# A change to a kernel

A Trainium2 kernel in Tile. Each change is traced through the code before it is run; then its result is given, and at the end why.

## The inputs

From the reference program:

~~~python
kernel_name = 'mk_metaformer_d4_conv_nchw128_50a030'
~~~

The reference program's inputs, by name, type and shape:

~~~text
x: float32 [4, 128, 64, 64]
L0_conv_w_reduce: float32 [32, 128]
L0_conv_b_reduce: float32 [32]
L0_conv_w_span: float32 [392, 32]
L0_conv_b_span: float32 [392]
L0_ffn_W: float32 [128, 128]
L0_ffn_V: float32 [128, 128]
L0_ffn_gamma: float32 [128]
L0_ffn_beta: float32 [128]
L1_conv_w_off: float32 [18, 128, 3, 3]
L1_conv_b_off: float32 [18]
L1_conv_w_mod: float32 [9, 128, 3, 3]
L1_conv_b_mod: float32 [9]
L1_conv_weight: float32 [128, 128, 3, 3]
L1_conv_bias: float32 [128]
L1_ffn_gate_w: float32 [64, 128]
L1_ffn_gate_b: float32 [64]
L1_ffn_weight1: float32 [64, 129, 512]
L1_ffn_weight2: float32 [64, 513, 128]
L2_conv_reweight: float32 [124, 128, 3, 3]
L2_conv_conv_w: float32 [4, 128, 3, 3]
L2_ffn_gate_w: float32 [64, 128]
L2_ffn_gate_b: float32 [64]
L2_ffn_weight1: float32 [64, 129, 512]
L2_ffn_weight2: float32 [64, 513, 128]
L3_conv_w_qkv: float32 [384, 128]
L3_conv_w_out: float32 [128, 128]
L3_conv_b_out: float32 [128]
L3_ffn_router_w: float32 [128, 8]
L3_ffn_router_b: float32 [8]
L3_ffn_expert_w: float32 [8, 128, 128]
L3_ffn_expert_b: float32 [8, 128]
~~~

## The kernel

This version passes the check below. Parts that the changes do not touch are left out, as marked.

~~~python
from contextlib import ExitStack
from functools import partial
import concourse.bass as bass
import concourse.tile as tile
from concourse import mybir
from concourse.masks import make_identity
from concourse._compat import with_exitstack
F32 = mybir.dt.float32
BF16 = mybir.dt.bfloat16
I32 = mybir.dt.int32
U32 = mybir.dt.uint32
AF = mybir.ActivationFunctionType
ALU = mybir.AluOpType
AX = mybir.AxisListType
PSUM = bass.MemoryType.PSUM
ENG = mybir.EngineType
ORDERED = {ENG.PE, ENG.Activation, ENG.DVE, ENG.Pool}
P = 128
B, H, W = 4, 64, 64
N = H * W
CH = 512
NCH = N // CH
ROWS = CH // W
NT = N // P
class Net:
    def __init__(self, tc, ins, out, const, xs):
# ... lines 27 to 29 left out
        self.ident = const.tile([P, P], F32, name="ident")
        make_identity(nc, self.ident)
        self.cent = const.tile([P, P], F32, name="cent")
        nc.vector.tensor_scalar_add(self.cent, self.ident, -1.0 / P)
        self.ewin = const.tile([P, 63], F32, name="ewin")
        nc.vector.memset(self.ewin, 0.0)
        nc.vector.memset(self.ewin[:, 31:32], 1.0 / P)
        self.eps = {}
        for e in (1e-5, 1e-6):
            t = const.tile([P, 1], F32, name=f"eps{len(self.eps)}")
            nc.vector.memset(t, e)
            self.eps[e] = t
    def row_of_ones(self, n, j):
        return self.ident[0:n, j : j + 1].to_broadcast([n, P])
    def chunk(self, b, c):
        return self.xs[:, b, c * CH : (c + 1) * CH]
    def layernorm(self, batches, eps, dst, sb, ps, banks=2, deep=1):
        self.centred(batches, eps, dst, sb, ps, banks, deep)()
    def centred(self, batches, eps, dst, sb, ps, banks=2, deep=1):
# ... lines 49 to 51 left out
        pv = ps.tile([P, CH], F32, name="ln_var", tag="pv", bufs=deep)
        squares = []
        for j, (b, c) in enumerate(todo):
            pd = ps.tile([P, CH], F32, name="ln_d", tag="pd", bufs=banks)
# ... lines 56 to 58 left out
            sq = sb.tile([P, CH], F32, name="ln_sq", tag="ln_sq", bufs=4)
            nc.scalar.activation(sq, pd, AF.Square)
            squares.append(sq)
            if j % 4 == 3:
                r = j // 4
                for q in range(4):
                    nc.tensor.matmul(
                        pv[32 * q : 32 * q + 32],
                        self.ewin[:, 31 - r : 63 - r],
                        squares[j - 3 + q],
                        start=r == 0,
                        stop=j == n - 1,
                    )
        rstd = sb.tile([P, CH], F32, name="ln_rstd", tag="ln_rstd", bufs=deep)
        nc.scalar.activation(rstd, pv, AF.Sqrt, bias=self.eps[eps])
        nc.vector.reciprocal(rstd, rstd)
        def scaled():
            for j, (b, c) in enumerate(todo):
                rows = slice(32 * (j % 4), 32 * (j % 4) + 32)
                own = 32 * (j % 4) + j // 4
                pb = ps.tile([P, CH], F32, name="ln_r", tag="pd", bufs=banks)
                nc.tensor.matmul(
                    pb,
                    self.ident[rows, own : own + 1].to_broadcast([32, P]),
                    rstd[rows],
                    start=True,
                    stop=True,
                )
                d = dst(b, c)
                nc.vector.tensor_mul(d, d, as_shape(pb, d))
        return scaled
    def normed(self, b, eps, dst, sb, bank):
        nc = self.nc
        pv = bank("pv")
        squares = []
        def variances(r):
            for q in range(4):
                nc.tensor.matmul(
                    pv[32 * q : 32 * q + 32],
                    self.ewin[:, 31 - r : 63 - r],
                    squares[4 * r + q],
                    start=r == 0,
                    stop=r == 1,
                )
        for c in range(NCH):
            pd = bank()
            nc.tensor.matmul(pd, self.cent, self.chunk(b, c), start=True, stop=True)
            d = dst(c)
            nc.vector.tensor_copy(d, as_shape(pd, d))
            sq = sb.tile([P, CH], F32, name="ln_sq", tag="ln_sq", bufs=6)
            nc.scalar.activation(as_shape(sq, d), d, AF.Square)
            squares.append(sq)
            if c == 5:
                variances(0)
            yield
        variances(1)
        rstd = sb.tile([P, CH], F32, name="ln_rstd", tag="ln_rstd")
        nc.scalar.activation(rstd, pv, AF.Sqrt, bias=self.eps[eps])
        nc.vector.reciprocal(rstd, rstd)
        yield
        for c in range(NCH):
            rows = slice(32 * (c % 4), 32 * (c % 4) + 32)
            own = 32 * (c % 4) + c // 4
            pb = bank()
            nc.tensor.matmul(
                pb, self.ident[rows, own : own + 1].to_broadcast([32, P]), rstd[rows], start=True, stop=True
            )
            d = dst(c)
            nc.vector.tensor_mul(d, d, as_shape(pb, d))
            if c % 2:
                yield
def as_shape(t, like):
    return t.rearrange("p (r w) -> p r w", w=like.shape[2]) if len(like.shape) == 3 else t
def padded_pair(net, pool, pad, name):
    side = H + 2 * pad
    out = []
    for i in range(2):
        t = pool.tile([P, side, side], F32, name=f"{name}{i}", bufs=1)
        net.nc.gpsimd.memset(t, 0.0)
        out.append(t)
    return out
def involution(net):
    tc, nc, ins = net.tc, net.nc, net.ins
    K, DIL, PAD, CR = 7, 2, 6, 32
    SIDE = H + 2 * PAD
    TAPS, BLOCKS = 4, 4
    UNITS = 2 * K
    BAND = 16
    SEEN = BAND + 2 * PAD
    SPAN = BAND * W
    EXTRA = DIL * (TAPS - 1)
    with ExitStack() as ctx:
        dram = ctx.enter_context(tc.tile_pool(name="inv_dram", bufs=1, space=bass.MemoryType.DRAM))
        image = dram.tile([B, P, SIDE * SIDE + EXTRA], F32, name="inv_image")
        reds = dram.tile([B, P, N], F32, name="inv_reds")
        held = ctx.enter_context(tc.tile_pool(name="inv_in", bufs=2))
        wspan = held.tile([P, UNITS * BLOCKS * TAPS * 2], F32, name="wspan", bufs=1)
        bias = held.tile([P, UNITS, BLOCKS], F32, name="bspan", bufs=1)
        def load(band):
            b, r = divmod(band, H // BAND)
            seen = held.tile([P, BLOCKS, SEEN * SIDE], F32, name="inv_seen", tag="inv_seen")
            red = held.tile([P, SPAN], F32, name="inv_red", tag="inv_red")
# ... lines 161 to 170 left out
        with tc.tile_pool(name="inv_a", bufs=2) as sb, tc.tile_pool(name="inv_a_ps", bufs=2, space=PSUM) as ps:
            wred = sb.tile([P, TAPS, CR], F32, name="wred", bufs=1)
            bred = sb.tile([P, 1], F32, name="bred", bufs=1)
# ... lines 174 to 176 left out
            zero = sb.tile([P, PAD * SIDE + EXTRA], F32, name="inv_zero", bufs=1)
# ... lines 178 to 181 left out
            rows = [
                [sb.tile([P, ROWS, SIDE], F32, name=f"inv_rows{i}_{c}", bufs=1) for c in range(NCH)]
# ... lines 184 to 195 left out
            def inside(b, c):
                return rows[b % 2][c][:, :, PAD : PAD + W]
            second = net.centred([0], 1e-6, inside, sb, ps, 4, 2)
            for b in range(B):
# ... lines 200 to 202 left out
                for c in range(NCH):
# ... lines 204 to 208 left out
                    pr = ps.tile([P, CH], F32, name="inv_pr", tag="pr")
# ... lines 210 to 216 left out
                    rd = sb.tile([P, CH], F32, name="inv_rd", tag="inv_rd")
# ... lines 218 to 221 left out
        sb = ctx.enter_context(tc.tile_pool(name="inv", bufs=2))
        ps = ctx.enter_context(tc.tile_pool(name="inv_ps", bufs=1, space=PSUM))
        wtap = sb.tile([P, UNITS * BLOCKS * TAPS * 2, 16], F32, name="wtap", bufs=1)
        nc.vector.tensor_copy(wtap, wspan.unsqueeze(2).to_broadcast(list(wtap.shape)))
        wtap = wtap.rearrange("p (u n m) c -> p u n (m c)", u=UNITS, n=BLOCKS)
        fold = sb.tile([P, CR], F32, name="inv_fold", bufs=1)
# ... lines 228 to 230 left out
        def make(unit, seen, red, n):
# ... lines 232 to 234 left out
            for blk in (2 * n, 2 * n + 1):
                pk = ps.tile([P, 2, CH], F32, name="inv_pk", tag="pk", bufs=3)
# ... lines 237 to 248 left out
                prod = sb.tile([P, 2, CH], F32, name="inv_prod", tag="inv_prod", bufs=8)
                of = prod[0:m].rearrange("p h (r x) -> p (h r) x", x=W)
                by = bias[0:m, unit, blk : blk + 1]
                if blk == 1:
                    nc.scalar.activation(prod[0:m], pk[0:m], AF.Identity, bias=by)
                    nc.gpsimd.tensor_mul(of, view, of)
                else:
                    nc.vector.scalar_tensor_tensor(
                        out=of,
# ... lines 258 to 262 left out
                    )
                prods.append(prod)
            return prods
        def add(unit, po, prods, h):
            m = P - CR * (unit % 2)
            for blk, prod in enumerate(prods):
                nc.tensor.matmul(
                    po[CR * blk : CR * (blk + 1), h, :],
                    fold[0:m],
                    prod[0:m, h, :],
                    start=unit == 0,
                    stop=unit == UNITS - 1,
                )
        with tc.manual_schedule(engines=ORDERED):
            before = None
            for band in range(B * H // BAND):
                b, r = divmod(band, H // BAND)
                seen, red = loaded.pop(0)
                po = ps.tile([P, 2, CH], F32, name="inv_out", tag="out")
                for unit in range(UNITS):
# ... lines 283 to 291 left out
                if band + 2 < B * H // BAND:
                    loaded.append(load(band + 2))
            for h in range(2):
                add(*before[0:3], h)
            nc.vector.tensor_add(before[3], before[3], before[1].rearrange("p h t -> p (h t)"))
def recurrence(net):
    tc, nc, ins = net.tc, net.nc, net.ins
    LEN, WARM, MOST, BLK = 32, 20, 1.05, 2
    SEGS = N // LEN
    PAIR = B // 2
    PART = CH // LEN
    with (
        tc.tile_pool(name="rnn", bufs=1) as sb,
        tc.tile_pool(name="rnn_y", bufs=3) as yp,
        tc.tile_pool(name="rnn_ps", bufs=2, space=PSUM) as ps,
    ):
        w = sb.tile([P, P], F32, name="rnn_w")
        nc.sync.dma_start(w, ins["L0_ffn_W"])
        wt = sb.tile([P, P], F32, name="rnn_wt")
        nc.sync.dma_start(wt, ins["L0_ffn_Wt"])
        vt = sb.tile([P, P], F32, name="rnn_vt")
        nc.sync.dma_start(vt, ins["L0_ffn_Vt"])
        gb = sb.tile([P, 2], F32, name="rnn_gb")
        nc.sync.dma_start(gb[:, 0:1], ins["L0_ffn_gamma"])
        nc.sync.dma_start(gb[:, 1:2], ins["L0_ffn_beta"])
        xn = sb.tile([P, LEN, B, SEGS], F32, name="rnn_xn")
        ends = [sb.tile([P, PAIR, SEGS + 1], F32, name=f"rnn_ends{g}") for g in range(2)]
        for e in ends:
            nc.gpsimd.memset(e, 0.0)
        stats = sb.tile([P, LEN, nc.vector.BN_STATS_DIM], F32, name="rnn_stats")
        mv = sb.tile([P, nc.vector.BN_AGGR_DIM], F32, name="rnn_mv")
        scale = sb.tile([P, 1], F32, name="rnn_scale")
        shift = sb.tile([P, 1], F32, name="rnn_shift")
        norm = sb.tile([P, 1], F32, name="rnn_norm")
        beyond = sb.tile([1, 2], F32, name="rnn_beyond")
        flag = sb.tile([1, 1], I32, name="rnn_flag")
        def bank(tag="pd"):
            return ps.tile([P, CH], F32, name=f"rnn_{tag}", tag=tag, bufs={"pd": 3, "pv": 1}[tag])
        def statistics(t):
            pw = bank()
            nc.tensor.matmul(pw, wt, xn[:, t].rearrange("p b s -> p (b s)"), start=True, stop=True)
            nc.vector.bn_stats(stats[:, t, :], pw)
        with tc.manual_schedule(engines=ORDERED):
            pt = bank()
            nc.tensor.matmul(pt[:, 0:P], vt, vt, start=True, stop=True)
            nc.vector.tensor_reduce(norm, pt[:, 0:P], AX.X, ALU.add, apply_absolute_value=True)
            parts = [
                net.normed(
                    b, 1e-5, lambda c, b=b: xn[:, :, b, c * PART : (c + 1) * PART].rearrange("p t s -> p s t"), sb, bank
                )
                for b in range(B)
            ]
            for _ in range(NCH + 1):
                next(parts[0])
            pt = bank()
            nc.tensor.transpose(pt[0:1, 0:P], norm, net.ident)
            nc.vector.tensor_reduce(beyond[:, 0:1], pt[0:1, 0:P], AX.X, ALU.max)
            nc.vector.tensor_scalar(beyond[:, 1:2], beyond[:, 0:1], MOST, None, op0=ALU.is_gt)
            nc.vector.tensor_copy(flag, beyond[:, 1:2])
            for b in range(1, B):
                for n in range(NCH):
                    next(parts[b])
                    if n % 2:
                        next(parts[b - 1], None)
                next(parts[b])
            for _ in parts[B - 1]:
                pass
            for t in range(LEN):
                statistics(t)
            nc.vector.bn_aggr(mv, stats.rearrange("p j s -> p (j s)"))
            nc.scalar.activation(scale, mv[:, 1:2], AF.Sqrt, bias=net.eps[1e-5])
            nc.vector.reciprocal(scale, scale)
            nc.vector.tensor_mul(scale, scale, gb[:, 0:1])
            nc.vector.tensor_scalar_mul(w, w, scale)
            pt = bank()
            nc.tensor.transpose(pt[:, 0:P], w, net.ident)
            nc.vector.tensor_copy(wt, pt[:, 0:P])
            nc.vector.tensor_mul(shift, mv[:, 0:1], scale)
            nc.vector.tensor_sub(shift, gb[:, 1:2], shift)
        sums = net.xs.rearrange("p b (s t) -> p t b s", t=LEN)
        def inputs(t, g):
            py = ps.tile([P, BLK, PAIR, SEGS], F32, name=f"rnn_py{g}", tag=f"py{g}", bufs=2)
            nc.tensor.matmul(
                py, wt, xn[:, t : t + BLK, g * PAIR : (g + 1) * PAIR, :], start=True, stop=True
            )
            return py
        def sweep(first, add, starts):
            last = list(starts)
            py = [inputs(first, g) for g in range(2)]
            for t0 in range(first, LEN, BLK):
                ys = [
                    yp.tile([P, BLK, PAIR, SEGS], F32, name=f"rnn_y{g}", tag=f"y{g}") for g in range(2)
                ]
                after = [None, None]
                for i in range(BLK):
                    for g in range(2):
                        if last[g] is not None:
                            nc.tensor.matmul(
                                py[g][:, i], vt, last[g], start=False, stop=True, skip_group_check=True
                            )
                        end = t0 + i == LEN - 1 and not add
                        last[g] = ends[g][:, :, 1 : SEGS + 1] if end else ys[g][:, i]
                        nc.scalar.activation(last[g], py[g][:, i], AF.Sigmoid, bias=shift)
                        if i == 0 and t0 + BLK < LEN:
                            after[g] = inputs(t0 + BLK, g)
                for g in range(2):
# ... lines 398 to 401 left out
        def begin():
            return [e[:, :, 0:SEGS] for e in ends]
        with tc.manual_schedule(engines=ORDERED):
            sweep(LEN - WARM, False, (None, None))
        with tc.If(nc.values_load(flag[0:1, 0:1], min_val=0, max_val=1) > 0):
            with tc.For_i(0, SEGS - 1, 1):
                sweep(0, False, begin())
        with tc.manual_schedule(engines=ORDERED):
            sweep(0, True, begin())
def deformable(net):
    tc, nc, ins = net.tc, net.nc, net.ins
    KK, PAD = 9, 1
    SIDE = H + 2
    NO = 3 * KK
    Q4 = 4
    BANKS = {"pt": 3, "out": 2, "pd": 1, "pv": 1}
    GATHERED = 16
    with ExitStack() as ctx:
        dram = ctx.enter_context(tc.tile_pool(name="dcn_dram", bufs=1, space=bass.MemoryType.DRAM))
        tables = [dram.tile([SIDE, SIDE, 4, P], F32, name=f"dcn_table{b}") for b in range(B)]
        one = ctx.enter_context(tc.tile_pool(name="dcn", bufs=1))
        sb = ctx.enter_context(tc.tile_pool(name="dcn_s", bufs=2))
        ps = ctx.enter_context(tc.tile_pool(name="dcn_ps", bufs=2, space=PSUM))
        woff = one.tile([P, KK, 32], F32, name="dcn_woff")
# ... lines 426 to 428 left out
        boff = one.tile([P, 1], F32, name="dcn_boff")
# ... lines 430 to 433 left out
        wk = one.tile([P, KK, P], F32, name="dcn_wk")
        nc.sync.dma_start(wk, ins["L1_conv_weight"])
        bias = one.tile([P, 1], F32, name="dcn_bias")
        nc.sync.dma_start(bias, ins["L1_conv_bias"])
        zero = one.tile([SIDE, P], F32, name="dcn_zero")
        nc.vector.memset(zero, 0.0)
        grids = []
        for axis in range(2):
            grid = one.tile([P, NT, KK], I32, name=f"dcn_grid{axis}")
# ... lines 443 to 449 left out
            t = one.tile([P, NT, KK], F32, name=f"dcn_at{axis}")
# ... lines 451 to 453 left out
        def new(name, dtype=F32):
            kept = 2 if name == "idx" or name[0] == "w" else 1
            return sb.tile([P, NT, KK], dtype, name=f"dcn_{name}", tag=f"dcn_{name}", bufs=kept)
        made = {}
        def plan(b):
            xp = pads[b % 2]
            def bank(tag="pd" if b else "pt"):
                return ps.tile([P, CH], F32, name=f"dcn_{tag}", tag=tag, bufs=BANKS[tag])
            def inside(c):
                return xp[:, PAD + c * ROWS : PAD + (c + 1) * ROWS, PAD : PAD + W]
# ... lines 464 to 470 left out
            squares = []
            def variances(r):
                for q in range(4):
                    nc.tensor.matmul(
                        pv[32 * q : 32 * q + 32],
                        net.ewin[:, 31 - r : 63 - r],
                        squares[4 * r + q],
                        start=r == 0,
                        stop=r == 1,
                    )
            for c in range(NCH):
# ... lines 482 to 489 left out
                sq = sb.tile([P, CH], F32, name="ln_sq", tag="ln_sq", bufs=4)
# ... lines 491 to 495 left out
            rstd = sb.tile([P, CH], F32, name="ln_rstd", tag="ln_rstd", bufs=1)
# ... lines 497 to 513 left out
            for c2 in range(NCH // 2):
                xt = sb.tile([W, 2 * ROWS, P], F32, name="dcn_xt", tag="dcn_xt")
# ... lines 516 to 530 left out
            off = sb.tile([P, NT, NO], F32, name="dcn_off", tag="dcn_off", bufs=1)
            for c4 in range(NCH // Q4):
# ... lines 533 to 546 left out
                om = sb.tile([P, CH], F32, name="dcn_om", tag="dcn_om", bufs=1)
# ... lines 548 to 598 left out
        def taken(m, two):
            rows, idx, wq, j, k = m
            gs = []
            for i in two:
                g = sb.tile([P, 4 * P], F32, name="dcn_g", tag="g", bufs=GATHERED)
# ... lines 604 to 610 left out
            def weight(q, i):
                return wq[q][:, j + i, k : k + 1]
            ones, sums = [], []
            for i, g in zip(two, gs):
                s = sb.tile([P, P], F32, name="dcn_one", tag="one", bufs=10)
# ... lines 616 to 624 left out
            for i, g in zip(two, gs):
                s = sb.tile([P, P], F32, name="dcn_sum", tag="sum", bufs=10)
# ... lines 627 to 636 left out
        def joined(pt, two, ones, sums):
            for i, one_, s in zip(two, ones, sums):
                out = pt[:, i * P : (i + 1) * P]
                nc.tensor.matmul(out, one_, net.ident, start=i == 0, stop=False)
                nc.tensor.matmul(out, s, net.ident, start=False, stop=i == 3)
        parts = ps.tile([P, 2, P], F32, name="dcn_part", bufs=1)
        with tc.manual_schedule(engines=ORDERED):
# ... lines 644 to 648 left out
            def at(lag, do, *args):
                later.setdefault(n + lag, []).append(partial(do, *args))
            def turn_back(k, pt, po, b, c):
                st = sb.tile([P, CH], F32, name="dcn_st", tag="st")
                nc.scalar.copy(st, pt)
                at(2, convolve, k, st, po, b, c)
            def convolve(k, st, po, b, c):
                nc.tensor.matmul(po, wk[:, k, :], st, start=k == 0, stop=k == KK - 1)
                if k == KK - 1:
                    at(2, finish, b, c, po)
            def finish(b, c, po):
                xo = net.chunk(b, c)
                nc.vector.scalar_tensor_tensor(out=xo, in0=po, scalar=bias, in1=xo, op0=ALU.add, op1=ALU.add)
            def step():
                nonlocal n
                n += 1
                for do in later.pop(n, ()):
                    do()
                next(side, None)
            for b in range(B):
# ... lines 669 to 672 left out
                for c in range(NCH):
                    po = ps.tile([P, CH], F32, name="dcn_out", tag="out", bufs=BANKS["out"])
                    for k in range(KK):
                        pt = ps.tile([P, CH], F32, name="dcn_pt", tag="pt", bufs=BANKS["pt"])
# ... lines 677 to 684 left out
def expert_choice(net, layer):
    tc, nc, ins = net.tc, net.nc, net.ins
    E, D, HID = 64, P, 512
    NH = HID // P
    EG = 4
    GROUPS = E // EG
    CG = P // EG
    PAIRS = B // 2
    EARLY, LATE = 3, 2
    GONE = -3.0e38
    w1, w2 = ins[f"L{layer}_ffn_weight1"], ins[f"L{layer}_ffn_weight2"]
    with ExitStack() as ctx:
        keep = ctx.enter_context(tc.tile_pool(name="moe", bufs=1))
        early = ctx.enter_context(tc.tile_pool(name="moe_w", bufs=EARLY))
        gate = keep.tile([D, E], F32, name="moe_gate")
        nc.sync.dma_start(gate, ins[f"L{layer}_ffn_gate_w"])
        gbias = keep.tile([P, 1], F32, name="moe_gbias")
        b2 = keep.tile([P, D], F32, name="moe_b2")
# ... lines 703 to 705 left out
        b1 = keep.tile([E, HID], F32, name="moe_b1")
        nc.sync.dma_start(b1, w1[:, D, :])
        b1t = keep.tile([P, NH, E], F32, name="moe_b1t")
        pooled = keep.tile([P, E, CG], F32, name="moe_pooled")
        nc.gpsimd.memset(pooled, 0.0)
        acts = [keep.tile([P, NH, EG, CG], F32, name=f"moe_act{i}") for i in range(2)]
        for t in acts:
            nc.gpsimd.memset(t, 0.0)
        FROM = E - EG
        back = keep.tile([P, PAIRS, FROM + P], F32, name="moe_back")
# ... lines 716 to 719 left out
        chosen = [keep.tile([P, N], F32, name=f"moe_chosen{i}") for i in range(PAIRS)]
        totals = [keep.tile([P, 1], F32, name=f"moe_total{i}") for i in range(PAIRS)]
        cgate = keep.tile([D, E], F32, name="moe_cgate")
        def load(g):
            wp = early if g % (EARLY + LATE) < EARLY else late
            e0 = g * EG
            t1 = wp.tile([D, EG, HID], F32, name="moe_w1", tag="w1")
            nc.sync.dma_start(t1, w1[e0 : e0 + EG, 0:D, :].rearrange("e d h -> d e h"))
            t2 = wp.tile([P, EG, NH * D], F32, name="moe_w2", tag="w2")
            nc.sync.dma_start(t2, w2[e0 : e0 + EG, 0:HID, :].rearrange("e (p i) o -> p e (i o)", i=NH))
            return t1, t2
        weights = [load(g) for g in range(EARLY)]
        with (
            tc.tile_pool(name="moe_a", bufs=2) as sb,
            tc.tile_pool(name="moe_a_ps", bufs=3, space=PSUM) as ps,
            tc.manual_schedule(engines=ORDERED),
        ):
            def bank(tag, name):
                return ps.tile([P, CH], F32, name=f"moe_{name}", tag=tag, bufs=3 if tag in "ab" else 1)
            stats = {}
            def stat(p, j):
                if j == 0:
                    stats[p] = (bank("pv", "pv"), [])
                pv, squares = stats[p]
                pd = bank("a", "pd")
                nc.tensor.matmul(pd, net.cent, net.chunk(2 * p + j // NCH, j % NCH), start=True, stop=True)
                sq = sb.tile([P, CH], F32, name="moe_sq", tag="moe_sq", bufs=6)
                nc.scalar.activation(sq, pd, AF.Square)
                squares.append(sq)
                if j % 4 == 1 and j > 4:
                    variances(p, j // 4 - 1)
            def variances(p, r):
                pv, squares = stats[p]
                for q in range(4):
                    nc.tensor.matmul(
                        pv[32 * q : 32 * q + 32],
                        net.ewin[:, 31 - r : 63 - r],
                        squares[4 * r + q],
                        start=r == 0,
                        stop=r == 3,
                    )
            rstds, turned = {}, {}
            def scales(p):
                variances(p, 3)
                rstd = sb.tile([P, CH], F32, name="moe_rstd", tag="moe_rstd")
                nc.scalar.activation(rstd, stats[p][0], AF.Sqrt, bias=net.eps[1e-5])
                rstds[p] = rstd
            def inverted(p):
                nc.vector.reciprocal(rstds[p], rstds[p])
            def turn_scales(p):
                pt = bank("a", "pr")
                for k in range(4):
                    nc.tensor.transpose(pt[:, k * P : (k + 1) * P], rstds[p][:, k * P : (k + 1) * P], net.ident)
                turned[p] = sb.tile([P, 2, NCH, 4], F32, name="moe_turned", tag="moe_turned")
                nc.vector.tensor_copy(
                    turned[p].rearrange("p i (a q) k -> p k q (i a)", q=4),
                    pt.rearrange("p (k q r) -> p k q r", q=4, r=32)[:, :, :, 0:4],
                )
# ... lines 778 to 799 left out
            def largest(p):
                top = sb.tile([P, 8], F32, name="moe_top", tag="moe_top")
                nc.vector.max(out=top, in_=chosen[p])
                neg = sb.tile([P, 1], F32, name="moe_neg", tag="moe_neg")
                nc.vector.tensor_scalar_mul(neg, top[:, 0:1], -1.0)
                tops[p] = (top, neg)
            def exponentials(p):
                exps[p] = sb.tile([P, N], F32, name="moe_exp", tag="moe_exp", bufs=1)
                nc.scalar.activation(exps[p], chosen[p], AF.Exp, bias=tops[p][1], accum_out=totals[p])
            def choose(p):
                lg = chosen[p]
                nc.vector.match_replace(out=lg, in_to_replace=tops[p][0], in_values=lg, imm_value=GONE)
                nc.vector.reciprocal(totals[p], totals[p])
                nc.vector.scalar_tensor_tensor(
                    out=lg, in0=lg, scalar=GONE, in1=exps[p], op0=ALU.is_equal, op1=ALU.mult
                )
                diags[p] = sb.tile([P, P], F32, name="moe_diag", tag="moe_diag")
                nc.vector.tensor_scalar_mul(diags[p], net.ident, totals[p])
            accs = {}
            def pool(p, t, on_scalar):
# ... lines 820 to 826 left out
                tt = sb.tile([P, 3, P], F32, name="moe_tt", tag="moe_tt", bufs=3)
# ... lines 828 to 840 left out
            def gather(p, t, tt):
                for i in range(2):
                    half = slice(i * E, (i + 1) * E)
                    nc.tensor.matmul(
                        accs[p][:, half],
                        tt[:, 1 + i, :],
                        tt[:, 0, half],
                        start=t == 0 and i == 0,
                        stop=t == NT - 1 and i == 1,
                    )
            def centre(p):
                raw = sb.tile([P, 2 * E], F32, name="moe_raw", tag="moe_raw")
                nc.scalar.copy(raw, accs[p])
                pc = bank("a", "pc")[:, 0 : 2 * E]
                nc.tensor.matmul(pc, net.cent, raw, start=True, stop=True)
                nc.vector.tensor_copy(
                    pooled[:, :, 2 * p : 2 * p + 2], pc.rearrange("p (i e) -> p e i", e=E)
                )
# ... lines 859 to 905 left out
        ob = ctx.enter_context(tc.tile_pool(name="moe_out", bufs=1))
        ots = [ob.tile([P, D], F32, name=f"moe_ot{i}") for i in range(PAIRS)]
        with (
            tc.tile_pool(name="moe_b", bufs=2) as sb,
            tc.tile_pool(name="moe_b_ps", bufs=2, space=PSUM) as ps,
            tc.tile_pool(name="moe_w_b", bufs=LATE) as late,
            tc.manual_schedule(engines=ORDERED),
        ):
            def first(g):
                e0 = g * EG
                t1, t2 = weights.pop(0) if weights else load(g)
                ph = ps.tile([P, HID], F32, name="moe_ph", tag="ph")
                for j in range(EG):
                    nc.tensor.matmul(
                        ph[j * CG : (j + 1) * CG], pooled[:, e0 + j, :], t1[:, j, :], start=True, stop=True
                    )
                hs = sb.tile([P, HID], F32, name="moe_hs", tag="hs")
                nc.scalar.copy(hs, ph)
                return hs, t2
            def turn(g, hs):
                e0 = g * EG
                pt = ps.tile([P, NH, EG, CG], F32, name="moe_pt2", tag="pt2")
                for i in range(NH):
                    nc.tensor.transpose(pt[:, i].rearrange("p j k -> p (j k)"), hs[:, i:HID:NH], net.ident)
                hid = sb.tile([P, NH, EG, B], F32, name="moe_hid", tag="hid")
# ... lines 931 to 938 left out
            def second(g, act, t2):
                po = ps.tile([P, D], F32, name="moe_po", tag="po")
# ... lines 941 to 949 left out
                out = sb.tile([P, D], F32, name="moe_outs", tag="outs", bufs=3)
                nc.vector.tensor_copy(out, po)
                return out
            handed = ps.tile([P, PAIRS, D], F32, name="moe_handed", tag="handed", bufs=1)
            def hand(g, out):
                for p in range(PAIRS):
                    nc.tensor.matmul(
                        handed[:, p, :],
                        back[:, p, FROM - EG * g : FROM - EG * g + P],
                        out,
                        start=g == 0 and p == 0,
                        stop=g == GROUPS - 1 and p == PAIRS - 1,
                    )
# ... lines 963 to 975 left out
        with tc.tile_pool(name="moe_c_ps", bufs=8, space=PSUM) as ps:
            for p in range(PAIRS):
                for c in range(NCH):
                    for i in range(2):
                        py = ps.tile([P, CH], F32, name="moe_py", tag="py")
# ... lines 981 to 986 left out
def convolution(net):
    tc, nc, ins = net.tc, net.nc, net.ins
    KK, PAD, CLIPPED = 9, 1, 124
    with tc.tile_pool(name="conv", bufs=2) as sb, tc.tile_pool(name="conv_ps", bufs=2, space=PSUM) as ps:
        wk = sb.tile([P, KK, P], F32, name="conv_w", bufs=1)
# ... lines 992 to 997 left out
        def bank(tag="pd"):
            return ps.tile([P, CH], F32, name=f"conv_{tag}", tag=tag, bufs={"pd": 4, "po": 3, "pv": 1}[tag])
        def clipped(b):
            def inside(c):
                return pads[b % 2][:, PAD + c * ROWS : PAD + (c + 1) * ROWS, PAD : PAD + W]
            for n, _ in enumerate(net.normed(b, 1e-6, inside, sb, bank)):
                if n > NCH:
                    c2 = n - NCH - 1
                    for c in (2 * c2, 2 * c2 + 1):
                        nc.vector.tensor_scalar(inside(c), inside(c), -1.0, 1.0, op0=ALU.max, op1=ALU.min)
                yield
        with tc.manual_schedule(engines=ORDERED):
# ... lines 1010 to 1026 left out
def attention(net):
    tc, nc, ins = net.tc, net.nc, net.ins
    HEADS, DH = 4, 32
    SCALE = DH ** (-0.5)
    QT = CH // P
    NG = B * NCH
    LEAD = 6
    with ExitStack() as ctx:
        dram = ctx.enter_context(tc.tile_pool(name="att_dram", bufs=1, space=bass.MemoryType.DRAM))
        waiting = [dram.tile([P, N], F32, name=f"att_waiting{b}") for b in range(B)]
        one = ctx.enter_context(tc.tile_pool(name="att", bufs=1))
        wo = one.tile([P, P], F32, name="att_wo")
        nc.sync.dma_start(wo, ins["L3_conv_w_out"])
        bo = one.tile([P, 1], F32, name="att_bo")
        nc.sync.dma_start(bo, ins["L3_conv_b_out"])
        ones_b = one.tile([P, P], BF16, name="att_ones_b")
        nc.vector.memset(ones_b, 1.0)
        ones_f = one.tile([P, DH], F32, name="att_ones_f")
        nc.vector.memset(ones_f, 1.0)
        ident_b = one.tile([P, P], BF16, name="att_ident_b")
        nc.vector.tensor_copy(ident_b, net.ident)
        parts = one.tile([P, QT, P], BF16, name="att_parts")
        nc.vector.memset(parts, 0.0)
        cw = one.tile([P, 3 * P], F32, name="att_cw")
        with tc.tile_pool(name="att_w", bufs=1) as wp, tc.tile_pool(name="att_w_ps", bufs=1, space=PSUM) as ps:
            wqkv = wp.tile([P, 3 * P], F32, name="att_wqkv")
            nc.sync.dma_start(wqkv, ins["L3_conv_w_qkv"])
            pw = ps.tile([P, CH], F32, name="att_pw")
            nc.tensor.matmul(pw[:, 0 : 3 * P], net.cent, wqkv, start=True, stop=True)
            nc.vector.tensor_copy(cw, pw[:, 0 : 3 * P])
        sb = ctx.enter_context(tc.tile_pool(name="att_s", bufs=2))
        ps = ctx.enter_context(tc.tile_pool(name="att_ps", bufs=1, space=PSUM))
        def bank(tag, dtype=F32):
            return ps.tile([P, CH], dtype, name=f"att_{tag}", tag=tag, bufs={"sc": 3}.get(tag, 1))
        def banks():
            return ps.tile([P, 2, CH], F32, name="att_mx", tag="mx", bufs=2)
        def new_query():
            return sb.tile([P, CH], F32, name="att_q", tag="att_q", bufs=3)
        def pair():
            return sb.tile([P, 2, CH], F32, name="att_pair", tag="att_pair", bufs=1)
        state = {}
        def project(b):
            ks = sb.tile([P, N], F32, name="att_k", tag="att_k")
            scale = sb.tile([P, CH], F32, name="att_scale", tag="att_scale", bufs=1)
            turned = sb.tile([P, NCH, QT], F32, name="att_turned", tag="att_turned")
# ... lines 1072 to 1136 left out
        def query(b, c):
            q = new_query()
            nc.sync.dma_start(q, waiting[b][:, c * CH : (c + 1) * CH])
            state[b][1][c] = q
        vals = {}
        def values(b, c):
            if c == 0:
                vals[b] = one.tile([P, NT, P], F32, name="att_vals", tag="att_vals")
            pv = bank("sc").rearrange("p (t c) -> p t c", c=P)
            for t in range(QT):
                tok = slice((QT * c + t) * P, (QT * c + t + 1) * P)
                nc.tensor.matmul(pv[:, t, :], net.xs[:, b, tok], cw[:, 2 * P : 3 * P], start=True, stop=True)
            nc.vector.tensor_mul(
                vals[b][:, QT * c : QT * (c + 1), :],
                pv,
                state[b][2][:, c, :].unsqueeze(2).to_broadcast([P, QT, P]),
            )
        lows = {}
        def pass_a(g):
# ... lines 1156 to 1158 left out
            low = sb.tile([P, QT, HEADS], F32, name="att_low", tag="att_low")
            for t in range(QT):
                most = sb.tile([P, HEADS, NCH], F32, name="att_most", tag="att_most")
# ... lines 1162 to 1185 left out
        def finish_a(low, left):
            part = parts.rearrange("p t (h j) -> p t h j", h=HEADS)
            left = left.rearrange("p (t h) -> p t h", h=HEADS)
            nc.vector.tensor_copy(left, low)
            for j in range(3):
                nc.vector.tensor_copy(part[:, :, :, j], left)
                if j < 2:
                    nc.vector.tensor_sub(left, left, part[:, :, :, j])
        def bring(g):
            pt = bank("sc", BF16)
            for t in range(QT):
                nc.tensor.transpose(pt[:, t * P : (t + 1) * P], parts[:, t, :], ident_b)
            rows = sb.tile([P, CH], BF16, name="att_rows", tag="att_rows")
            nc.vector.tensor_copy(rows, pt)
            lows[g] = rows
        def lowered(g, h, upto):
            pe = bank("sc")
            lower(pe, g, h, slice(0, upto))
            return pe
        def lower(pe, g, h, cols):
            r = slice(h * DH, (h + 1) * DH)
            nc.tensor.matmul(pe[:, cols], ones_b[r], lows[g][r, cols], start=cols.start == 0, stop=False)
# ... lines 1208 to 1220 left out
        def add_up(block, t, ex):
            name = "sum" if t % 3 == 1 else "acc"
            if t < 2:
                block[name] = sb.tile([P, HEADS, CH], F32, name=f"att_{name}", tag=f"att_{name}", bufs=2)
                if t == 1:
                    nc.sync.dma_start(block["sum"], ex)
                else:
                    nc.gpsimd.tensor_copy(block["acc"], ex)
            elif t % 3 == 1:
                nc.gpsimd.dma_start(block["sum"], ex, accum_op=ALU.add)
            else:
                nc.gpsimd.tensor_add(block["acc"], block["acc"], ex)
        def join(block):
            nc.gpsimd.dma_start(block["sum"], block["acc"], accum_op=ALU.add)
        def take(block):
            block["hidden"] = sb.tile([P, CH], F32, name="att_hidden", tag="att_hidden", bufs=1)
            nc.scalar.copy(block["hidden"], block["pv"])
        def total(block):
            po = bank("sc")
            for h in range(HEADS):
                nc.tensor.matmul(
                    po[h * DH : (h + 1) * DH], ones_f, block["sum"][:, h, :], start=True, stop=True
                )
            block["inv"] = sb.tile([P, CH], F32, name="att_inv", tag="att_inv", bufs=1)
            nc.vector.tensor_copy(block["inv"], po)
        def invert(block, i):
            part = block["inv"][:, i * P : (i + 1) * P]
            nc.vector.reciprocal(part, part)
        def scale(block):
            nc.gpsimd.tensor_mul(block["hidden"], block["hidden"], block["inv"])
        def project_out(block, g):
            po = bank("sc")
            for h in range(HEADS):
                r = slice(h * DH, (h + 1) * DH)
                nc.tensor.matmul(po[r], wo[:, r], block["hidden"], start=True, stop=True)
            xo = net.chunk(*divmod(g, NCH))
            nc.vector.scalar_tensor_tensor(out=xo, in0=po, scalar=bo, in1=xo, op0=ALU.add, op1=ALU.add)
        with tc.manual_schedule(engines=ORDERED):
# ... lines 1259 to 1270 left out
            def at(slot, do, *args):
                queue.setdefault(slot, []).append(partial(do, *args))
            first = lowered(0, 2, CH // 2)
            before = None
            for g in range(NG):
# ... lines 1276 to 1280 left out
                for t in range(NT):
                    slot = g * NT + t
                    ex = sb.tile([P, HEADS, CH], F32, name="att_ex", tag="att_ex", bufs=5)
# ... lines 1284 to 1335 left out
def top2_experts(net):
    tc, nc, ins = net.tc, net.nc, net.ins
    E, Q4 = 8, 4
    QUADS = B * NCH // Q4
    with ExitStack() as ctx:
        one = ctx.enter_context(tc.tile_pool(name="top2", bufs=1))
        sb = ctx.enter_context(tc.tile_pool(name="top2_s", bufs=2))
        ps = ctx.enter_context(tc.tile_pool(name="top2_ps", bufs=2, space=PSUM))
        wr = one.tile([P, 32], F32, name="top2_wr")
        nc.sync.dma_start(wr, ins["L3_ffn_router_w"])
        br = one.tile([P, 1, E], F32, name="top2_br")
        nc.sync.dma_start(br[:, 0, :], ins["L3_ffn_router_b"].to_broadcast([P, E]))
        be = one.tile([P, Q4, P], F32, name="top2_be")
        nc.sync.dma_start(be, ins["L3_ffn_expert_b"].rearrange("r (q c) -> r q c", c=P))
        we = one.tile([P, E, P], F32, name="top2_we")
        nc.sync.dma_start(we, ins["L3_ffn_expert_w"].rearrange("e d c -> d e c"))
        number = one.tile([P, 16, E], I32, name="top2_number")
        nc.gpsimd.iota(number, pattern=[[0, 16], [1, E]], base=-E, channel_multiplier=0)
        rank = one.tile([P, 16, E], F32, name="top2_rank")
        nc.vector.tensor_scalar_mul(rank, number, -1.0)
        gates = []
        for i in range(2):
            t = one.tile([P, Q4, P], F32, name=f"top2_gates{i}")
            nc.vector.memset(t, 0.0)
            gates.append(t)
        def bank(tag):
            return ps.tile([P, CH], F32, name=f"top2_{tag}", tag=tag, bufs={"pw": 4}.get(tag, 2))
        def small(name, last=1):
            shape = [P, 16, last] if last > 1 else [P, 16]
            return sb.tile(shape, F32, name=f"top2_{name}", tag=f"top2_{name}")
        def of_token(t):
            return t.unsqueeze(2).to_broadcast([P, 16, E])
        def first_best(lg, name):
            most = small(f"most{name}")
            nc.vector.tensor_reduce(most, lg, AX.X, ALU.max)
            hit = small(f"hit{name}", E)
            nc.vector.tensor_tensor(hit, lg, of_token(most), ALU.is_equal)
            nc.vector.tensor_mul(hit, hit, rank)
            place = small(f"place{name}")
            nc.vector.tensor_reduce(place, hit, AX.X, ALU.max)
            nc.vector.tensor_tensor(hit, rank, of_token(place), ALU.is_equal)
            return most, hit
        def choose(pt, g):
            v = pt.rearrange("p (k q c) -> p k q c", k=Q4, q=Q4)
            rstd = sb.tile([P, Q4, Q4], F32, name="top2_rstd", tag="top2_rstd")
# ... lines 1381 to 1411 left out
        def prepare(quad):
            b, r = divmod(quad, NCH // Q4)
            d = sb.tile([P, Q4, CH], F32, name="top2_d", tag="top2_d")
            squares = []
            for q in range(Q4):
# ... lines 1417 to 1419 left out
                sq = sb.tile([P, CH], F32, name="top2_sq", tag="top2_sq", bufs=4)
# ... lines 1421 to 1430 left out
            lt = sb.tile([P, CH], F32, name="top2_lt", tag="top2_lt")
# ... lines 1432 to 1443 left out
            gt = sb.tile([P, CH], F32, name="top2_gt", tag="top2_gt")
# ... lines 1445 to 1447 left out
        def gated(quad, q, i):
# ... lines 1449 to 1458 left out
            for j in range(4):
                xg = sb.tile([P, CH], F32, name="top2_xg", tag="top2_xg", bufs=9)
# ... lines 1461 to 1464 left out
        with tc.manual_schedule(engines=ORDERED):
# ... lines 1466 to 1484 left out
PHASES = (
# ... lines 1486 to 1495 left out
def metaformer(ctx, tc, ins, out):
    nc = tc.nc
    const = ctx.enter_context(tc.tile_pool(name="const", bufs=1))
    xs = const.tile([P, B, N], F32, name="xs")
    for b in range(B):
        nc.sync.dma_start(xs[:, b, :], ins["x"][b])
    net = Net(tc, ins, out, const, xs)
    for phase in PHASES:
        phase(net)
# ... lines 1505 to 1507 left out
    def column(v):
        return v.reshape(-1, 1)
    def taps(v):
        return v.reshape(v.shape[0], v.shape[1], 9).transpose(1, 2, 0)
# ... lines 1512 to 1536 left out
    bias = np.zeros((4, 4, 4, 2, 4, P), np.float32)
# ... lines 1538 to 1541 left out
def kernel(**inputs):
# ... lines 1543 to 1546 left out
    for name, v in laid_out(inputs).items():
        arrays[f"in_{name}"] = v
        ins[name] = nc.dram_tensor(
            f"in_{name}", v.shape, mybir.dt.from_np(v.dtype), kind="ExternalInput"
        ).ap()
    out = nc.dram_tensor("out", (B, P, N), F32, kind="ExternalOutput").ap()
# ... lines 1553 to 1557 left out
~~~

## The check

Each version is built for the chip and then run in the instruction-level simulator with its race detector on. The run must end, and the outputs must be finite and agree with the reference within bounds. A version can fail by a data race, a semaphore race, a deadlock, NaN or inf, wrong values, a read of memory that it has not written, or a refusal by the build. The simulator fills memory that was never written with NaN and refuses most reads of bytes that still belong to an earlier tile. Tile gives a tile its slot at its first write; tiles of one tag take their slots in the order in which the code first writes them, while other ready work may be reordered; a deadlock over slots is found when the kernel is built.

## Change 1, to the kernel above

~~~diff
--- before.py
+++ after.py
@@ -127,6 +127,62 @@
             nc.vector.tensor_mul(d, d, as_shape(pb, d))
             if c % 2:
                 yield
+    def normed_groups(self, n, eps, sb, bank, scaled, by_scalar, ahead=2):
+        nc = self.nc
+        PN = n * NCH
+        ds, rstds = {}, {}
+        def stat(p, j, pv, squares):
+            pd = bank()
+            nc.tensor.matmul(pd, self.cent, self.chunk(n * p + j // NCH, j % NCH), start=True, stop=True)
+            d = sb.tile([P, CH], F32, name="ln_d", tag="ln_d", bufs=PN + ahead)
+            if by_scalar[p]:
+                nc.scalar.copy(d, pd)
+            else:
+                nc.vector.tensor_copy(d, pd)
+            sq = sb.tile([P, CH], F32, name="ln_sq", tag="ln_sq", bufs=6)
+            nc.scalar.activation(sq, pd, AF.Square)
+            squares.append(sq)
+            ds[p, j] = d
+        def variances(r, pv, squares):
+            for q in range(4):
+                nc.tensor.matmul(
+                    pv[32 * q : 32 * q + 32],
+                    self.ewin[:, 31 - r : 63 - r],
+                    squares[4 * r + q],
+                    start=r == 0,
+                    stop=r == PN // 4 - 1,
+                )
+        def scale(p, r):
+            pbs = []
+            for q in range(4):
+                rows = slice(32 * q, 32 * q + 32)
+                own = 32 * q + r
+                pb = bank("pb")
+                nc.tensor.matmul(
+                    pb, self.ident[rows, own : own + 1].to_broadcast([32, P]), rstds[p][rows], start=True, stop=True
+                )
+                pbs.append(pb)
+            for q, pb in enumerate(pbs):
+                j = 4 * r + q
+                scaled(n * p + j // NCH, j % NCH, ds.pop((p, j)), pb)
+        for p in range(B // n):
+            pv, squares = bank("pv"), []
+            for j in range(PN):
+                stat(p, j, pv, squares)
+                if j % 4 == 1 and j > 4:
+                    variances(j // 4 - 1, pv, squares)
+                if p and j % 4 == 3 and j > 4:
+                    scale(p - 1, j // 4 - 1)
+            variances(PN // 4 - 1, pv, squares)
+            rstd = sb.tile([P, CH], F32, name="ln_rstd", tag="ln_rstd", bufs=2)
+            nc.scalar.activation(rstd, pv, AF.Sqrt, bias=self.eps[eps])
+            nc.vector.reciprocal(rstd, rstd)
+            rstds[p] = rstd
+        scale(B // n - 2, PN // 4 - 1)
+        yield
+        for r in range(PN // 4):
+            scale(B // n - 1, r)
+            yield
 def as_shape(t, like):
     return t.rearrange("p (r w) -> p r w", w=like.shape[2]) if len(like.shape) == 3 else t
 def padded_pair(net, pool, pad, name):
@@ -300,11 +356,9 @@
     SEGS = N // LEN
     PAIR = B // 2
     PART = CH // LEN
-    with (
-        tc.tile_pool(name="rnn", bufs=1) as sb,
-        tc.tile_pool(name="rnn_y", bufs=3) as yp,
-        tc.tile_pool(name="rnn_ps", bufs=2, space=PSUM) as ps,
-    ):
+    with ExitStack() as ctx:
+        sb = ctx.enter_context(tc.tile_pool(name="rnn", bufs=1))
+        yp = ctx.enter_context(tc.tile_pool(name="rnn_y", bufs=3))
         w = sb.tile([P, P], F32, name="rnn_w")
         nc.sync.dma_start(w, ins["L0_ffn_W"])
         wt = sb.tile([P, P], F32, name="rnn_wt")
@@ -325,39 +379,36 @@
         norm = sb.tile([P, 1], F32, name="rnn_norm")
         beyond = sb.tile([1, 2], F32, name="rnn_beyond")
         flag = sb.tile([1, 1], I32, name="rnn_flag")
-        def bank(tag="pd"):
-            return ps.tile([P, CH], F32, name=f"rnn_{tag}", tag=tag, bufs={"pd": 3, "pv": 1}[tag])
-        def statistics(t):
+        def statistics(p, t, bank):
             pw = bank()
-            nc.tensor.matmul(pw, wt, xn[:, t].rearrange("p b s -> p (b s)"), start=True, stop=True)
-            nc.vector.bn_stats(stats[:, t, :], pw)
-        with tc.manual_schedule(engines=ORDERED):
-            pt = bank()
+            nc.tensor.matmul(pw, wt, xn[:, t : t + 2, 2 * p : 2 * p + 2, :], start=True, stop=True)
+            nc.vector.bn_stats(stats[:, p * LEN // 2 + t // 2, :], pw)
+        def scaled(b, c, d, pb):
+            to = xn[:, :, b, c * PART : (c + 1) * PART].rearrange("p t s -> p s t")
+            nc.vector.tensor_mul(to, as_shape(d, to), as_shape(pb, to))
+        with (
+            tc.tile_pool(name="rnn_a", bufs=1) as sa,
+            tc.tile_pool(name="rnn_a_ps", bufs=1, space=PSUM) as pa,
+            tc.manual_schedule(engines=ORDERED),
+        ):
+            def bank(tag="pd"):
+                return pa.tile([P, CH], F32, name=f"rnn_{tag}", tag=tag, bufs={"pd": 3, "pv": 1, "pb": 4}[tag])
+            pt = bank("pb")
             nc.tensor.matmul(pt[:, 0:P], vt, vt, start=True, stop=True)
             nc.vector.tensor_reduce(norm, pt[:, 0:P], AX.X, ALU.add, apply_absolute_value=True)
-            parts = [
-                net.normed(
-                    b, 1e-5, lambda c, b=b: xn[:, :, b, c * PART : (c + 1) * PART].rearrange("p t s -> p s t"), sb, bank
-                )
-                for b in range(B)
-            ]
-            for _ in range(NCH + 1):
-                next(parts[0])
-            pt = bank()
+            parts = net.normed_groups(2, 1e-5, sa, bank, scaled, (False, True))
+            next(parts)
+            pt = bank("pb")
             nc.tensor.transpose(pt[0:1, 0:P], norm, net.ident)
             nc.vector.tensor_reduce(beyond[:, 0:1], pt[0:1, 0:P], AX.X, ALU.max)
             nc.vector.tensor_scalar(beyond[:, 1:2], beyond[:, 0:1], MOST, None, op0=ALU.is_gt)
             nc.vector.tensor_copy(flag, beyond[:, 1:2])
-            for b in range(1, B):
-                for n in range(NCH):
-                    next(parts[b])
-                    if n % 2:
-                        next(parts[b - 1], None)
-                next(parts[b])
-            for _ in parts[B - 1]:
-                pass
-            for t in range(LEN):
-                statistics(t)
+            for t in range(0, LEN, 2):
+                statistics(0, t, bank)
+                if t % 8 == 6:
+                    next(parts)
+            for t in range(0, LEN, 2):
+                statistics(1, t, bank)
             nc.vector.bn_aggr(mv, stats.rearrange("p j s -> p (j s)"))
             nc.scalar.activation(scale, mv[:, 1:2], AF.Sqrt, bias=net.eps[1e-5])
             nc.vector.reciprocal(scale, scale)
@@ -368,6 +419,7 @@
             nc.vector.tensor_copy(wt, pt[:, 0:P])
             nc.vector.tensor_mul(shift, mv[:, 0:1], scale)
             nc.vector.tensor_sub(shift, gb[:, 1:2], shift)
+        ps = ctx.enter_context(tc.tile_pool(name="rnn_ps", bufs=2, space=PSUM))
         sums = net.xs.rearrange("p b (s t) -> p t b s", t=LEN)
         def inputs(t, g):
             py = ps.tile([P, BLK, PAIR, SEGS], F32, name=f"rnn_py{g}", tag=f"py{g}", bufs=2)
~~~

### Trace

1. The diff, hunk by hunk.
- Hunk 1 adds `normed_groups`: SBUF tags `ln_d` (bufs `PN + ahead`), `ln_sq` (6), `ln_rstd` (2), and PSUM tags `pd`, `pv`, `pb` through `bank`.
- Hunk 2 turns the `with` of `recurrence` into an `ExitStack`; `rnn_ps` is no longer opened here.
- Hunk 3 rewrites `statistics` to take two time steps and two batches, adds `scaled`, opens pools `rnn_a` and `rnn_a_ps` (pd 3, pv 1, pb 4), and replaces the four `normed` generators with one `normed_groups(2, ...)`.
- Hunk 4 opens `rnn_ps` after `rnn_a_ps` has closed.

2. Constants. n = 2, NCH = 8, PN = 16, B // n = 2, `ahead` = 2, so `ln_d` has 18 slots. LEN = 32, SEGS = 128, PART = 16.

3. PSUM space. `rnn_a_ps` holds 3 + 1 + 4 = 8 banks of 2 KiB, the whole of PSUM. `rnn_ps` now opens later, with py0 and py1 at 2 slots each; a tile is 2·2·128·4 = 2048 bytes, so 4 banks. The two pools never coexist, so both fit.

4. SBUF space per partition while `rnn_a` is open. `xs` 65536; `xn` 32·4·128·4 = 65536; `ln_d` 18·2048 = 36864; `ln_sq` 12288; `ln_rstd` 4096; `rnn_y` two tags × 3 × 2048 = 12288; w, wt, vt 1536; `ends` 2·1032, about 2100; `stats` under 1 KiB; constants about 1.4 KiB. The sum is near 203,000 bytes, about 198 KiB. The Trainium skill, "SBUF — State Buffer", gives about 208 KiB usable after the descriptor scratch, which leaves roughly 10 KiB. Lines 27 to 29 of `__init__` are left out.

5. Life of an `ln_d` tile. It is first written in `stat` by `nc.vector.tensor_copy(d, pd)` for p = 0 and by `nc.scalar.copy(d, pd)` for p = 1. Its only reader is `nc.vector.tensor_mul(to, as_shape(d, to), as_shape(pb, to))`, reached through `scaled(..., ds.pop((p, j)), pb)` in `scale`. The slot returns only after that multiply.

6. Group p = 0. The guard `if p and ...` is false, so `scale` never runs. Tiles (0,0) to (0,15) take 16 of the 18 slots and all remain live.

7. Group p = 1, trip by trip. `scale(p - 1, j // 4 - 1)` needs `j % 4 == 3 and j > 4`, so it is emitted at j = 7, 11, 15, after `stat` of that trip.
- j = 0: 17 live. j = 1: 18 live.
- j = 2: the 19th tile needs a slot. At j = 3 the guard `j > 4` fails.
- Before the first `scale(0, 0)` in written order, 16 + 8 = 24 tiles have been written.
Can a release arrive early enough for tile (1,2)? It needs the multiply of some (0, j), the earliest being in `scale(0, 0)`.

8. What that multiply waits for. It reads `pb`, written by a PE matmul from `rstds[0]`. `rstds[0]` itself is ready at the end of group 0, so by data alone the multiply could run early. The whole block sits inside `tc.manual_schedule(engines=ORDERED)`, with `ORDERED = {ENG.PE, ENG.Activation, ENG.DVE, ENG.Pool}`, which names those engines to keep the written order. The Trainium skill, "PSUM — Partial Sum Buffer", states that the ScalarE and VectorE queues are strict FIFO and that matmuls start and complete in program order. On PE the written order is: pd(1,0) … pd(1,5), `variances(0)`, pd(1,6), pd(1,7), then the four `pb` matmuls.

9. Following PE forward. `pd` has 3 slots and each pd tile has two readers, the copy into `d` and the Square. For p = 1 both are on ScalarE.
- pd(1,2) is written; ScalarE reaches `nc.scalar.copy(d, pd)` for (1,2) and waits for an `ln_d` slot.
- pd(1,3) and pd(1,4) take the other two slots; their readers queue behind the stalled copy.
- pd(1,5) needs a fourth slot. All three are held by tiles whose readers are the stalled copy or stand behind it.
So PE stops at pd(1,5), ahead of the `pb` matmuls.

10. The cycle. Copy (1,2) waits for an `ln_d` slot; the slot waits for the VectorE multiply in `scale(0, 0)`; the multiply waits for the `pb` matmul; the matmul stands behind pd(1,5) on PE; pd(1,5) waits for a `pd` slot that copy (1,2) must free. `variances(0)` also stands ahead of the `pb` matmuls and needs squares (1,2) and (1,3), which ScalarE emits after that copy, a second edge into the same loop. Moving the copies of group 1 to ScalarE frees the VectorE queue but leaves the PE edge. With the written order kept, 24 slots are needed and 18 exist.

11. Other tags. `ln_sq` with 6 slots: squares 0 to 5 are written, `variances(0)` at j = 5 frees 0 to 3, then 4 to 9 are live at j = 9, exactly 6, and 12 to 15 end under `variances(3)`. `pv` with one slot is released by the Sqrt of group 0, which precedes group 1 on ScalarE. `pb` with 4 slots takes four tiles per `scale`; the first `pt = bank("pb")` is freed by its `tensor_reduce` long before. None of these blocks.

12. Variance layout. `ewin[:, 31 - r : 63 - r]` has its nonzero column at r, so chunk 4r + q lands on partition 32q + r for r = 0 to 3; `own = 32 * q + r` reads that partition. `start=r == 0` is set once per quadrant, and later rounds add zeros elsewhere. The indices agree.

13. Coverage of `xn` and `stats`. `scale(0, r)` runs for r = 0, 1, 2 in the loop and r = 3 before the first `yield`, so batches 0 and 1 are written before `statistics(0, ...)`. `next(parts)` at t = 6, 14, 22, 30 runs `scale(1, 0..3)` and meets four yields, with no StopIteration. `p * LEN // 2 + t // 2` covers 0 to 15 and 16 to 31; each matmul moves 2·2·128 = 512 columns, equal groups for `bn_aggr`.

14. Operands. The multiply takes one PSUM input, `pb`, and one SBUF input on partitions from 0. The ScalarE copy from PSUM is legal. For p = 0 VectorE and ScalarE both read one `pd` bank, a pair that Tile serializes by bank.

15. Weighing. Space, indices and coverage hold; SBUF has about 10 KiB of margin, a small chance of refusal. The shortage of `ln_d` slots in steps 7 to 10 follows from the written order on PE and ScalarE, whatever the timing, and a slot deadlock is found at build, before any value is computed. The forecast is a deadlock at the copy of tile (1,2).

Verdict before the run: it deadlocks (chance of passing: 5 in 100).

### Result

The version deadlocked.

~~~text
DeadlockException: Deadlock detected!
Tile ln_d_7675 (needed by I-7676, InstTensorCopy from kernel.py::139) is waiting for a slot of tag 'ln_d' (without tag= or offset=, a tile's tag is its name) of pool 'rnn_a' (bufs=18); all of that tag's slots are held by ln_d_7547, ln_d_7553, ln_d_7559, ln_d_7565, ln_d_7571, ln_d_7577, ln_d_7587, ln_d_7593, ln_d_7599, ln_d_7605, ln_d_7615, ln_d_7621, ln_d_7627, ln_d_7633, ln_d_7643, ln_d_7649, ln_d_7663, ln_d_7669.
Tile rnn_pd_7691 (needed by I-7692, InstMatmult from kernel.py::136) is waiting for a slot of tag 'pd' of pool 'rnn_a_ps' (bufs=3); all of that tag's slots are held by rnn_pd_7673, rnn_pd_7679, rnn_pd_7685.
If the tiles on a line above must be live at the same time, raise bufs= for their tag or give some of them another tag.
  line 1605, in kernel: with tile.TileContext(nc) as tc:
~~~

## Trying a fix

Steps 7 to 10 found this fault. `ln_d_7675` is tile (1,2), whose ScalarE copy at line 139 finds all 18 slots held; `rnn_pd_7691` is pd(1,5), and its three holders are pd(1,2) to pd(1,4). The repair writes `scale` of group 0 earlier.

~~~diff
--- before.py
+++ after.py
@@ -172,6 +172,6 @@
                 if j % 4 == 1 and j > 4:
                     variances(j // 4 - 1, pv, squares)
-                if p and j % 4 == 3 and j > 4:
-                    scale(p - 1, j // 4 - 1)
+                if p and j % 4 == 1:
+                    scale(p - 1, j // 4)
             variances(PN // 4 - 1, pv, squares)
             rstd = sb.tile([P, CH], F32, name="ln_rstd", tag="ln_rstd", bufs=2)
@@ -179,5 +179,4 @@
             nc.vector.reciprocal(rstd, rstd)
             rstds[p] = rstd
-        scale(B // n - 2, PN // 4 - 1)
         yield
         for r in range(PN // 4):
~~~

`scale(0, 0)` to `scale(0, 3)` now come at j = 1, 5, 9 and 13. Live `ln_d` tiles peak at 18, then drop to 14, so no nineteenth is needed. All four rounds precede the first `yield`, so the removed last call leaves no gap. No bytes are added: SBUF stays near 198 KiB and PSUM at 8 banks. The 6 `ln_sq` slots keep their order. Remaining risk lies in left-out lines and values never yet computed. Chance of passing: 88 in 100.

The patched version passed the check.

The pass confirms that the earlier `scale` closes the deadlock with 18 slots, and that the SBUF total fits; the patched version was not run on a chip. The patch cures the fault for the check. It gives up the lag before group 0's first multiply: the copy of (1,2) still waits for it. By reading, `ahead=5` alone would also serve, for 6144 bytes more; that was not run.

## Why change 1 failed

The deciding rule comes from `tc.manual_schedule(engines=ORDERED)`: PE and ScalarE keep their written order, and an `ln_d` slot returns only after the multiply in `scale` has read it. A wait for a slot is therefore safe only if the releasing multiply does not stand behind that wait. Before the change, `normed` wrote the centred values straight into `xn` through `dst`, so no slots had to return.

On a chip. The build stops while the instructions are being ordered, so no program exists and nothing reaches a chip.

The trace in hindsight. Steps 7 to 10 decided it: 18 slots, the late first `scale`, the stall at the copy of tile (1,2) and at pd(1,5). The message confirms both waits. Step 10 overstates the need when it says that 24 slots are needed: the three `pd` slots hold the stalled copy's own tile and the next two, so with 21 slots the copy of (1,5) stalls, pd(1,5) to pd(1,7) fit and the `pb` matmuls are reached (by reading, not run). Eighteen is short with the written order of change 1, but enough in the patched version, where `scale` comes at j = 1, 5, 9 and 13. The message names I-7676 an InstTensorCopy and no engine, but its line, kernel.py::139, is `nc.scalar.copy(d, pd)`, as step 9 placed it. Step 4 rested on left-out lines of `__init__`; the patched version passes with the same 18 slots, which settles the space doubt. Steps 11 to 14 cover lines that it largely keeps.

To carry over. When a change under `tc.manual_schedule` adds a tag whose tiles wait for a later reader, or moves a tile's last reader later, count the tiles of that tag first written before the first release in written order, and compare the peak with `bufs`. A shortfall deadlocks when the releasing instruction, or a producer that it waits for on another ordered engine, cannot run until the stalled write has run.
